# A change to a kernel

A Trainium2 kernel in raw Bass. Each change is traced through the code before it is run; then its result is given, and at the end why.

## The inputs

From the reference program:

~~~python
kernel_name = 'mk_prb_d1_jaxref_r8_7f3f34'
~~~

The reference program's inputs, by name, type and shape:

~~~text
L0_attn_X: float32 [8, 512, 128]
L0_attn_W_q: float32 [128, 128]
L0_attn_W_k: float32 [32, 128]
L0_attn_W_v: float32 [32, 128]
L0_attn_W_o: float32 [128, 128]
L0_ffn_centroids: float32 [8, 128]
L0_ffn_gamma: float32 [8, 128]
L0_ffn_beta: float32 [8, 128]
L0_ffn_W1: float32 [8, 512, 128]
L0_ffn_b1: float32 [8, 512]
L0_ffn_W2: float32 [8, 128, 512]
L0_ffn_b2: float32 [8, 128]
~~~

## The kernel

This version passes the check below. Parts that the changes do not touch are left out, as marked.

~~~python
from contextlib import ExitStack
import numpy as np
import concourse.bass as bass
from concourse import mybir
F32 = mybir.dt.float32
BF16 = mybir.dt.bfloat16
I32 = mybir.dt.int32
ALU = mybir.AluOpType
ACT = mybir.ActivationFunctionType
AX = mybir.AxisListType.X
P = 128
NB = 8
NI = 4
NK = NB * NI
S = 512
D = 128
NH = 16
NG = 4
NS = NB * NG
E = 8
F = 512
EPS = 1e-5
SCALE = 1.0 / float(np.sqrt(np.float32(8)))
NT = (NK * P + E * (P - 1)) // P
# ... lines 25 to 28 left out
K_LOW = 1177 + 512
KW = K_LOW + 128
# ... lines 31 to 50 stand in the diff
    return sum(not masked(m) for m in range(n))
def add(table, slot, item):
    table.setdefault(slot, []).append(item)
def plan():
# ... lines 55 to 67 stand in the diff
            if g == NG - 1:
                add(t["den"], W * n + W + HO + 7, b)
# ... lines 70 to 79 stand in the diff
        add(t["rope"], 3 if b == 2 else W * (b - 2) + 2, b)
    for b in range(1, NB):
        add(t["xnT"], 18 + 4 * (b - 1), b)
        add(t["rsc"], 20 + 4 * (b - 1), b)
    for b in range(NB):
        add(t["sq"], 19 + 4 * b, b)
    for i in range(12):
# ... lines 87 to 95 stand in the diff
        add(t["xrT"], s + 1, b)
# ... lines 97 to 137 stand in the diff
            return ctx.enter_context(nc.sbuf_tensor(name, shape, dt))
        def ps(name, shape, dt=F32):
            return ctx.enter_context(nc.psum_tensor(name, shape, dt))
        def dram(name, shape, dt=F32):
            return nc.dram_tensor(name, shape, dt, kind="Internal").ap()
        def sem(name):
            return ctx.enter_context(nc.semaphore(name))
        xs_d = dram("xs_d", (NT * P, XW))
# ... lines 146 to 152 stand in the diff
        idb = sb("idb", [P, P], BF16)
        trib = sb("trib", [P, P], BF16)
        oneb = sb("oneb", [P, P], BF16)
        lowb = sb("lowb", [P, P], BF16)
        cosT = cst[:, K_COS:K_COS + 256].rearrange("p (i c) -> p i c", i=NI)
        sinT = cst[:, K_SIN:K_SIN + 256].rearrange("p (i c) -> p i c", i=NI)
        wq = sb("wq", [P, P])
        wkv = sb("wkv", [P, 64])
        wo = sb("wo", [P, P])
# ... lines 162 to 165 left out
        rt = sb("rt", [P, NI, 64])
        xnT = sb("xnT", [P, S])
        xrT = sb("xrT", [P, S])
        qp = sb("qp", [P, 3, S], BF16)
# ... lines 170 to 186 stand in the diff
        rc = sb("rc", [P, 64])
        att = sb("att", [P, NI, D])
        rden = sb("rden", [P, NI, 4])
        attT = sb("attT", [P, 2, S])
# ... lines 191 to 196 left out
        sc = sb("sc", [P, NK, E])
# ... lines 198 to 202 left out
        cmpt = sb("cmpt", [P, NT, E])
        et = sb("et", [P, NT])
# ... lines 205 to 222 stand in the diff
        st_y = [sem(f"st_y{i}") for i in range(2)]
        st_x, st_out = sem("st_x"), sem("st_out")
        ld_yg = [sem(f"ld_yg{b}") for b in range(NB)]
        p_xrT, p_K, p_Q, p_V, p_xnT, p_rsc = (sem(n) for n in ("p_xrT", "p_K", "p_Q", "p_V", "p_xnT", "p_rsc"))
        p_mx, p_sc, p_mT, p_pv, p_wo = (sem(n) for n in ("p_mx", "p_sc", "p_mT", "p_pv", "p_wo"))
        p_Ot, p_aT, p_rt, p_xT, p_up, p_dn = (sem(n) for n in ("p_Ot", "p_aT", "p_rt", "p_xT", "p_up", "p_dn"))
        v_bn, v_ag, v_var, v_rcp, v_rs, v_n0 = (sem(n) for n in ("v_bn", "v_ag", "v_var", "v_rcp", "v_rs", "v_n0"))
        v_rope, v_sm0, v_nm2, v_rs2 = (sem(n) for n in ("v_rope", "v_sm0", "v_nm2", "v_rs2"))
        v_kr, v_k2, v_qr, v_q2, v_V, v_sc = (sem(n) for n in ("v_kr", "v_k2", "v_qr", "v_q2", "v_V", "v_sc"))
        v_mx, v_nm, v_rc, v_attn, v_acc, v_rden, v_att = (sem(n) for n in (
            "v_mx", "v_nm", "v_rc", "v_attn", "v_acc", "v_rden", "v_att"))
        v_rt, v_smx, v_oh, v_alpha, v_tot, v_rtm, v_pos, v_widx = (sem(n) for n in (
            "v_rt", "v_smx", "v_oh", "v_alpha", "v_tot", "v_rtm", "v_pos", "v_widx"))
        v_hT, v_tid, v_y, v_fin = (sem(n) for n in ("v_hT", "v_tid", "v_y", "v_fin"))
        a_sqrt, a_con, a_xrT, a_k0, a_k1, a_q0, a_q1 = (sem(n) for n in (
            "a_sqrt", "a_con", "a_xrT", "a_k0", "a_k1", "a_q0", "a_q1"))
        a_n, a_xnT, a_sq, a_ex, a_mT, a_O, a_xs = (sem(n) for n in ("a_n", "a_xnT", "a_sq", "a_ex", "a_mT", "a_O", "a_xs"))
# ... lines 240 to 305 stand in the diff
                e.dma_start(od[b][g], O[:, n % 2, :]).then_inc(st_o[n % 2], 16)
                if g == NG - 1:
# ... lines 308 to 310 left out
                    if b >= 1:
                        e.wait_ge(st_rd, 16 * b)
                    e.dma_start(rc[:, :], o[:, 8, :].rearrange("k (j t) -> k j t", t=64)).then_inc(ld_rc, 16)
# ... lines 314 to 316 left out
            def sums(b):
                e.wait_ge(v_rc, b + 1)
                e.dma_start(rd[b], rc[:, :]).then_inc(st_rd, 16)
                e.wait_ge(st_rd, 16 * (b + 1))
# ... lines 321 to 323 left out
                e.dma_start(den[:, :], src).then_inc(ld_den, 16)
# ... lines 325 to 329 left out
                e.dma_start(xt[t % 3], xs_d[t * P:t * P + P, :]).then_inc(ld_xt[t % 3], 16)
            load_x(0)
# ... lines 332 to 361 stand in the diff
                for n in at("od", s):
# ... lines 363 to 365 left out
            e.wait_ge(st_y[0], acted(NT - 1))
            e.wait_ge(st_y[1], acted(NT - 2))
            for b in range(NB):
                e.dma_start(xh[:, NI * b:NI * b + NI, 0:D],
                            ys_d[b * S:b * S + S, :].rearrange("(i p) d -> p i d", p=P)).then_inc(ld_yg[b], 16)
            for b in range(NB):
                if b == NB - 1:
                    e.wait_ge(v_acc, NB)
# ... lines 374 to 376 left out
            e.wait_ge(st_out, 16 * NB)
            e.wait_ge(zx, 16)
        def tensor_program(e):
            def claim(kind, i):
                m = emptied(kind, i)
                if m is not None:
                    e.wait_ge(*m)
                return bank(kind, i)
# ... lines 385 to 408 left out
            def project_q(b):
                o = claim("Q", b)
                e.wait_ge(a_xrT, b + 1)
                e.matmul(o[:, :], wq[:, :], xrT[:, :], start=True, stop=True).then_inc(p_Q, 1)
            def project_v(b):
                o = claim("V", b)
                e.wait_ge(a_xrT, b + 1)
                for i in range(NI):
# ... lines 417 to 437 stand in the diff
                o = claim("mT", n)[:, :].bitcast(BF16)
# ... lines 439 to 472 stand in the diff
                o = claim("wo", b)
                if b < NB - 1:
                    e.wait_ge(v_attn, b + 1)
                else:
                    e.wait_ge(a_aT, 1)
# ... lines 478 to 480 left out
            def turn_heads(n):
                q = n % 2
                o = claim("Ot", n)
                e.wait_ge(a_O, n + 1)
# ... lines 485 to 487 left out
            def turn_att():
                o = claim("aT", NB - 1)
                e.wait_ge(v_att, NG)
# ... lines 491 to 514 left out
            def tile_down(t, half):
# ... lines 516 to 519 left out
                e.wait_ge(a_h, 4 * t + 2 * half + 2)
# ... lines 521 to 525 left out
            e.wait_ge(l_c, 16)
            turn_r(0)
            e.wait_ge(l_w, 64)
            project_k(0)
            project_q(0)
            project_v(0)
            turn_n(0)
            router(0)
# ... lines 534 to 543 stand in the diff
                    turn_n(b)
                for b in at("rsc", s):
                    router(b)
                for i in at("route", s):
# ... lines 548 to 569 left out
        def vector_program(e):
# ... lines 571 to 611 left out
                e.tensor_tensor(kr[:, :], bank("K", b)[:, 0:P], kp[:, 0, :], ALU.subtract).then_inc(v_kr, 1)
# ... lines 613 to 619 left out
                e.tensor_tensor(qr[:, :], bank("Q", b)[:, :], qp[:, 0, :], ALU.subtract).then_inc(v_qr, 1)
# ... lines 621 to 623 left out
            def take_v(b):
                k0 = NI * (b % 3)
# ... lines 626 to 630 left out
                e.tensor_copy(V[:, k0:k0 + NI, :, 0:8],
                              bank("V", b)[:, 0:P].rearrange("p (i g d) -> p i g d", i=NI, g=NG)).then_inc(v_V, 1)
            def take_scores(b):
                e.wait_ge(p_rsc, b + 1)
                e.tensor_copy(sc[:, NI * b:NI * b + NI, :],
                              bank("rsc", b)[:, 0:NI * E].rearrange("p (i c) -> p i c", i=NI)).then_inc(v_sc, 1)
            def means(b):
                ks = slice(NI * b, NI * b + NI)
                if b == 0:
                    e.tensor_reduce(sm2[:, ks], xh[:, ks, 0:D], AX, ALU.add).then_inc(v_sm0, 1)
# ... lines 641 to 643 left out
                e.tensor_scalar(nm2[:, ks], sm2[:, ks], -1.0 / D, None, ALU.mult).then_inc(v_nm2, 1)
            def invert2():
                r = xh[:, :, C_RS]
                e.wait_ge(a_sq, NK)
                e.tensor_scalar(r, sq2[:, :], 1.0 / D, EPS, ALU.mult, ALU.add).then_inc(v_var, 1)
                e.wait_ge(a_sqrt, 3)
                e.reciprocal(r, r).then_inc(v_rcp, 1)
# ... lines 651 to 675 stand in the diff
                e.wait_ge(p_Ot, i + 1)
# ... lines 677 to 680 left out
                e.tensor_tensor(att[:, :, 32 * g:32 * g + 32].rearrange("p i (h d) -> p i h d", h=4), v[:, :, :, 0:8],
                                rden[:, :, :].unsqueeze(3).to_broadcast([P, NI, 4, 8]), ALU.mult).then_inc(v_att, 1)
            def mix(b):
                u = b % 2
                e.wait_ge(ld_att[u], 16 * (b // 2 + 1))
                e.wait_ge(ld_den, 16 * (b + 1))
                e.tensor_tensor(attT[:, u, :], attT[:, u, :], den[:, :], ALU.mult).then_inc(v_attn, 1)
            def accumulate(b):
# ... lines 689 to 693 left out
                e.tensor_tensor(xv, bank("wo", b)[:, :], xv, ALU.add).then_inc(v_acc, 1)
            def blend(b):
                e.wait_ge(ld_yg[b], 16)
                if b < NB - 1:
                    e.wait_ge(v_acc, b + 1)
                e.wait_ge(a_xs, NI * b + NI)
                for k in range(NI * b, NI * b + NI):
                    e.scalar_tensor_tensor(out=X[:, k, :], in0=xh[:, k, 0:D], scalar=alpha[:, k:k + 1], in1=X[:, k, :],
                                           op0=ALU.mult, op1=ALU.add).then_inc(v_fin, 1)
# ... lines 703 to 708 left out
                e.tensor_scalar(hT[:, t % 2, :], bank("xT", t)[:, 0:P], w[:, C_G:C_G + 1], w[:, C_B:C_B + 1], ALU.mult,
                                ALU.add).then_inc(v_hT, 1)
# ... lines 711 to 718 left out
                e.tensor_tensor(yt[:, t % 2, :], bank("dn", t)[:, 0:D], w[:, C_B2:C_B2 + D], ALU.add).then_inc(v_y, 1)
# ... lines 720 to 725 left out
            def route(i):
# ... lines 727 to 804 left out
            take_scores(0)
            for b in range(5, NB):
                stats(b)
            invert(1, NB, 2)
            for s in range(END + 30):
                for b in at("K", s - 2):
                    rest_k(b)
                for b in at("K", s - 4):
                    last_k(b)
                for b in at("Q", s - 2):
                    rest_q(b)
                for b in at("Q", s - 4):
# ... lines 817 to 839 left out
                if s == ROUTE + 2:
                    invert2()
                for b in at("den", s):
                    e.wait_ge(ld_rc, 16 * (b + 1))
                    e.reciprocal(rc[:, :], rc[:, :]).then_inc(v_rc, 1)
                for b in at("mix", s):
                    mix(b)
                if 0 <= s - (END + 9) < NB:
                    blend(s - (END + 9))
            accumulate(NB - 1)
        def scalar_program(e):
            def norm(b):
                if b == 1:
                    e.wait_ge(v_rs, 4)
                for k in range(NI * b, NI * b + NI):
                    e.activation(xh[:, k, 0:D], X[:, k, :], ACT.Identity, bias=nb1[:, k:k + 1], scale=rs1[:, k:k + 1],
                                 accum_out=sm2[:, k:k + 1]).then_inc(a_n, 1)
            def take_n(b):
# ... lines 858 to 860 left out
                e.activation(xnT[:, :], bank("xnT", b)[:, :], ACT.Copy).then_inc(a_xnT, 1)
            def take_r(b):
# ... lines 863 to 865 left out
                e.activation(xrT[:, :], bank("xrT", b)[:, :], ACT.Copy).then_inc(a_xrT, 1)
            def first_k(b):
                e.wait_ge(p_K, b + 1)
                if b >= 1:
                    e.wait_ge(st_k, 64 * b)
                e.activation(kp[:, 0, :], bank("K", b)[:, 0:P], ACT.Copy).then_inc(a_k0, 1)
            def second_k(b):
                e.wait_ge(v_kr, b + 1)
# ... lines 874 to 884 stand in the diff
                e.activation(qp[:, 1, :], qr[:, :], ACT.Copy).then_inc(a_q1, 1)
# ... lines 886 to 892 left out
            def residual(k):
                b = k // NI
                e.wait_ge(v_rs, 2 if b == 0 else 4)
                e.wait_ge(*normed(b))
# ... lines 897 to 916 stand in the diff
                e.wait_ge(p_pv, 4 * n + 4)
                if 2 <= n < NS - NG + 2:
# ... lines 919 to 925 stand in the diff
                e.activation(x[:, 0:D], x[:, 0:D], ACT.Identity, bias=x[:, C_NB:C_NB + 1],
                             scale=x[:, C_RS:C_RS + 1]).then_inc(a_xt, 1)
            def relu(t, half):
                w = wt[t % 3]
                if half == 0:
                    e.wait_ge(p_up, t + 1)
                    if t >= 2:
                        e.wait_ge(p_dn, t - 1)
                for c in (2 * half, 2 * half + 1):
                    e.activation(h1[:, t % 2, c, :], bank("up", t)[:, c * P:c * P + P], ACT.Relu,
                                 bias=w[:, C_B1 + c:C_B1 + c + 1]).then_inc(a_h, 1)
            e.wait_ge(v_var, 1)
            e.activation(rs1[:, 0:NI], rs1[:, 0:NI], ACT.Sqrt).then_inc(a_sqrt, 1)
            e.wait_ge(l_c, 16)
            for t, k in ((idb, K_ID), (trib, K_TRI), (oneb, K_ONE), (lowb, K_LOW)):
                e.activation(t[:, :], cst[:, k:k + P], ACT.Copy).then_inc(a_con, 1)
# ... lines 942 to 944 left out
            first_q(0)
            second_q(0)
            take_n(0)
# ... lines 948 to 962 stand in the diff
                    take_r(b)
                for b in at("K", s - 1):
                    first_k(b)
                for b in at("K", s - 3):
                    second_k(b)
                for b in at("Q", s - 1):
                    first_q(b)
                for b in at("Q", s - 3):
                    second_q(b)
                for n in at("mT", s - 1):
# ... lines 973 to 986 stand in the diff
                    e.wait_ge(p_wo, b - 1)
                    e.activation(attT[:, b % 2, :], bank("aT", b)[:, :], ACT.Copy).then_inc(a_aT, 1)
                for n, j in at("sc", s):
                    exp_unit(n, j)
                for b in at("norm", s):
                    norm(b)
                if s == ROUTE:
                    e.wait_ge(v_smx, 1)
                    e.activation(ea[:, :], smx[:, :], ACT.Exp, scale=-1.0).then_inc(a_al, 1)
                if s == ROUTE + 2:
# ... lines 997 to 1002 left out
        def gpsimd_program(e):
            def rope(b):
# ... lines 1005 to 1013 left out
                e.tensor_tensor(lo, xe, cosT, ALU.mult).then_inc(g_rope, 1)
                e.tensor_tensor(rt[:, :, :], xo, sinT, ALU.mult).then_inc(g_rope, 1)
                e.wait_ge(g_rope, c + 2)
                e.tensor_tensor(lo, lo, rt[:, :, :], ALU.subtract).then_inc(g_rope, 1)
                e.tensor_tensor(hi, xe, sinT, ALU.mult).then_inc(g_rope, 1)
                e.wait_ge(g_rope, c + 3)
# ... lines 1020 to 1029 stand in the diff
                if t == 0:
                    e.wait_ge(v_widx, 1)
                if t >= 3:
                    e.wait_ge(v_y, t - 2)
                e.indirect_dma_start(out=wt[t % 3], out_offset=None, in_=tab_d, in_offset=bass.IndirectOffsetOnAxis(
                    ap=widx[:, t:t + 1], axis=0)).then_inc(ld_wt[t % 3], 16)
            def scatter(k):
                if k == 0:
                    e.wait_ge(v_pos, 1)
                    e.wait_ge(zx, 16)
                    e.wait_ge(v_rs2, 1)
                    e.wait_ge(g_clr, 3)
                e.indirect_dma_start(out=xs_d, out_offset=bass.IndirectOffsetOnAxis(ap=posi[:, k:k + 1], axis=0),
                                     in_=xh[:, k, :], in_offset=None).then_inc(st_x, 16)
            def tile_out(t):
                e.wait_ge(v_y, t + 1)
# ... lines 1046 to 1050 left out
            e.memset(V[:, :, :, :], 1.0).then_inc(g_clr, 1)
            e.memset(xh[:, :, D + 3], 0.0).then_inc(g_clr, 1)
# ... lines 1053 to 1065 stand in the diff
                    weights(t)
                for k in at("scatter", s):
                    scatter(k)
# ... lines 1069 to 1076 left out
def kernel(**inputs):
# ... lines 1078 to 1099 left out
    cst[:, K_IE:K_IE + E] = np.arange(E)
    cst[:, K_IE8:K_IE8 + E] = np.arange(E) + 8
    cst[:, K_J:K_J + 32] = np.arange(32) * P
# ... lines 1103 to 1115 stand in the diff
        "cen": a["ffn_centroids"].T,
        "tab": tab.reshape(E * P, ROW),
# ... lines 1118 to 1128 left out
~~~

## The check

Each version is built for the chip and then run in the instruction-level simulator with its race detector on. The run must end, and the outputs must be finite and agree with the reference within bounds. A version can fail by a data race, a semaphore race, a deadlock, NaN or inf, wrong values, a read of memory that it has not written, or a refusal by the build. The simulator fills memory that was never written with NaN and refuses most reads of bytes that still belong to an earlier tile. The race detector takes semaphore waits and drains, with what follows from them, as order. Queue order serves between TensorE's matmuls and transposes, except in the row-tile case below; on another engine it does not order a compute instruction's write after an earlier compute instruction's read, whatever the distance. It also counts as data races, when nothing orders them, two engines on one PSUM bank and 32-partition quadrant, reads included; two matmuls from different row tiles of one tiling mode into one bank and quadrant; and two Pool instructions in which different Q7 cores both read or both write the same 16 partitions, the cores being counted from each operand's start partition. A wait on an engine's compute instruction covers its earlier compute instructions. Most reads of SBUF or PSUM bytes last written under another tensor's name are refused, padding included.

## Change 1, to the kernel above

~~~diff
--- before.py
+++ after.py
@@ -31,20 +31,34 @@
 XW = D + 4
 C_TOK, C_RS, C_NB = D, D + 1, D + 2
 NY = NK * P + NT * P
-MROW = 96
-MXU = [(3, [0]), (3, [1]), (3, [2]), (3, [3]), (2, [0]), (2, [1]), (2, [2]), (2, [3]), (1, [0, 1]), (1, [2, 3]),
-       (0, [0, 1, 2, 3])]
-MXC = [0, 1, 2, 3, 4, 5, 6, 7, 8, 10, 12, 16]
-SCU = [(0, [0]), (0, [1]), (0, [2]), (0, [3]), (1, [0]), (1, [1]), (1, [2]), (1, [3]), (2, [0, 1]), (2, [2, 3]),
-       (3, [0, 1, 2, 3])]
-SCJ = [4, 8, 10, 11]
-OFF = [0, 2048, 2048 + 1536, 2048 + 1536 + 1024]
-W = 11
-SO, PO, HO = 12, 21, 34
+QPART = [0, 0, 0, 1, 1, 2]
+KRUNS = [(0, 3), (24, 2), (40, 1)]
+ROWS = 48
+ROWSM = 50
+MXU = [(0, [(0, 3, 0)]), (1, [(0, 3, 0)]), (0, [(1, 3, 0)]), (1, [(1, 3, 0)]),
+       (0, [(0, 2, 0), (0, 0, 384)]), (1, [(0, 2, 0), (0, 0, 384)]),
+       (0, [(1, 2, 0), (1, 0, 384)]), (1, [(1, 2, 0), (1, 0, 384)]),
+       (0, [(0, 1, 0), (1, 1, 256)]), (1, [(0, 1, 0), (1, 1, 256)])]
+MXC = [0, 1, 2, 3, 4, 6, 8, 10, 12, 14, 16]
+SCU = [(1, [(0, 1, 0, 0)]), (0, [(0, 1, 0, 0)]), (1, [(1, 1, 0, 0)]), (0, [(1, 1, 0, 0)]),
+       (1, [(0, 1, 1, 0), (0, 1, 3, 384)]), (0, [(0, 1, 1, 0), (0, 1, 3, 384)]),
+       (1, [(1, 1, 1, 0), (1, 1, 3, 384)]), (0, [(1, 1, 1, 0), (1, 1, 3, 384)]),
+       (1, [(0, 2, 2, 0)]), (0, [(0, 2, 2, 0)])]
+SCO = [512, 0, 1536, 1024, 2560, 2048, 3584, 3072, 4608, 4096]
+NU = 10
+CUTS = [(4, 0), (8, 1), (8, 3), (10, 2)]
+CUT = [0, 1, 3, 2]
+LAST = 2
+W = 10
+SO, PO, HO = 12, 22, 30
+VO = [0, 1, 2, 1]
 M0, M1 = 4, 9
-ROUTE = 47
-TILES = 117
+ROUTE = 46
+TILES = 114
 END = W * NS + 11
+def prob(h, j):
+    o = 4096 + 512 * (h % 2) + 256 * (h // 2) if j == 2 else (2048 if j else 0) + 512 * h + (384 if j == 3 else 0)
+    return o, S - j * P
 def masked(n):
     return M0 <= n < M1
 def selects(n):
@@ -55,13 +69,13 @@
     t = {k: {} for k in ("norm rope xnT rsc sq xrT K Q V ops resid route weights scatter load xn in up dn out mx split "
                          "sc mT pv od den mix wo Ot aT").split()}
     for n in range(NS):
-        for j in range(11):
+        for j in range(NU):
             add(t["mx"], W * n + j, (n, j))
             add(t["sc"], W * n + W + SO + j, (n, j))
         add(t["split"], W * n + W - 1, n)
         add(t["mT"], W * n + W + 3, n)
-        for j in range(4):
-            add(t["pv"], W * n + W + PO + 3 * j, (n, j))
+        for j in (0, 1, 3, 2):
+            add(t["pv"], W * n + W + PO + VO[j], (n, j))
         b, g = n // NG, n % NG
         if b < NB - 1:
             add(t["od"], W * n + W + HO, n)
@@ -70,10 +84,10 @@
                 add(t["mix"], W * n + W + HO + 18, b)
                 add(t["wo"], W * n + W + HO + 22, b)
         else:
-            add(t["Ot"], W * n + W + PO + 11, n)
+            add(t["Ot"], W * n + W + PO + 8, n)
             if g == NG - 1:
-                add(t["aT"], W * n + W + PO + 13, b)
-                add(t["wo"], W * n + W + PO + 15, b)
+                add(t["aT"], W * n + W + PO + 10, b)
+                add(t["wo"], W * n + W + PO + 12, b)
     for b in range(3, NB):
         add(t["norm"], 2 * (b - 2), b)
     for b in range(2, NB):
@@ -87,9 +101,9 @@
         add(t["route"], ROUTE + i, i)
     for i in range(3):
         add(t["weights"], ROUTE + 14, i)
-        add(t["load"], ROUTE + 61, i)
+        add(t["load"], ROUTE + 60, i)
     for k in range(NK):
-        add(t["scatter"], ROUTE + 16 + int(1.4 * k), k)
+        add(t["scatter"], ROUTE + 16 + int(1.3 * k), k)
         add(t["resid"], 2 * W + W * k, k)
     for b in range(1, NB):
         s = W * (2 if b == 1 else 4 * b - 4)
@@ -97,41 +111,64 @@
         add(t["K"], s + 3, b)
         add(t["Q"], s + 5, b)
         add(t["V"], s + 7, b)
-        add(t["ops"], 34 if b == 1 else W * (4 * b - 2) + 2, b)
-    todo = []
+        add(t["ops"], 31 if b == 1 else W * (4 * b - 2) + 4, b)
+    tiles(t)
+    return t
+def misc_uses(t, first, last):
+    uses = []
+    def use(kind, s, after, items):
+        uses.extend((kind, i, s, s + after) for i in items)
+    for s in range(first, last):
+        use("wo", s, 1, t["wo"].get(s, []))
+        use("mT", s, 1, t["mT"].get(s, []))
+        use("xnT", s, 1, t["xnT"].get(s, []))
+        use("rsc", s, 1, t["rsc"].get(s, []))
+        use("rt", s, 5, [0 for i in t["route"].get(s, []) if i == 3])
+        for kind, after in (("xrT", 1), ("K", 2), ("Q", 2), ("V", 1)):
+            use(kind, s, after, t[kind].get(s, []))
+        use("xT", s, 1, t["in"].get(s, []))
+        use("dn", s, 2, [i for i, half in t["dn"].get(s, []) if half == 0])
+        use("up", s, 3, [i for i, half in t["up"].get(s, []) if half == 0])
+        use("pv", s, VO[LAST] + 1, [n for n, j in t["pv"].get(s, []) if j == 0])
+        use("Ot", s, 1, t["Ot"].get(s, []))
+        use("aT", s, 1, t["aT"].get(s, []))
+    return uses
+def assign(uses, patient):
+    held, got = [(-9, None)] * 3, {}
+    for kind, i, s, out in uses:
+        m = min(range(3), key=lambda m: held[m][0])
+        if held[m][0] >= s and not patient:
+            return None
+        got[kind, i] = (m, held[m][1])
+        held[m] = (out, (kind, i))
+    return got
+def tiles(t):
+    pace = (END - TILES) / (5 * NT + 3)
+    s, n = TILES, 0
+    add(t["xn"], TILES - 4, 0)
     for i in range(NT + 1):
-        if i < NT:
-            todo.append([("in", i)] + ([("xn", i + 1)] if i + 1 < NT else []))
-        if i > 0:
-            todo += [[("dn", (i - 1, 0))], [("dn", (i - 1, 1))]]
-        if i < NT:
-            todo += [[("up", (i, 0))], [("up", (i, 1))]]
-        if i > 0:
-            todo.append([("out", i - 1)])
-    add(t["xn"], TILES - 4, 0)
-    for i, items in enumerate(todo):
-        for kind, item in items:
-            add(t[kind], TILES + (END - TILES) * i // (len(todo) + 1), item)
-    return t
+        for kind, item, size in (("in", i, 1), ("dn", i - 1, 2), ("up", i, 2)):
+            if not 0 <= item < NT:
+                continue
+            s = max(s, TILES + int(pace * n))
+            while True:
+                for half in range(size):
+                    add(t[kind], s + half, item if size == 1 else (item, half))
+                if assign(misc_uses(t, s - 12, s + 12), False):
+                    break
+                for half in range(size):
+                    t[kind][s + half].pop()
+                s += 1
+            if kind == "in" and i + 1 < NT:
+                add(t["xn"], s, i + 1)
+            if kind == "dn":
+                add(t["out"], s + 3, item)
+            s, n = s + size, n + size
 PLAN = plan()
+FIRST = [(kind, 0, -1, -1) for kind in ("xrT", "K", "Q", "V", "xnT", "rsc")]
+PLACE = assign(FIRST + misc_uses(PLAN, 0, END + 30), True)
 def at(kind, slot):
     return PLAN[kind].get(slot, [])
-def misc_uses():
-    uses = [("xrT", 0), ("K", 0), ("Q", 0), ("V", 0), ("xnT", 0), ("rsc", 0)]
-    for s in range(END + 30):
-        uses += [("wo", b) for b in at("wo", s)]
-        uses += [("mT", n) for n in at("mT", s)]
-        uses += [("xnT", b) for b in at("xnT", s)] + [("rsc", b) for b in at("rsc", s)]
-        uses += [("rt", 0) for i in at("route", s) if i == 3]
-        for kind in ("xrT", "K", "Q", "V"):
-            uses += [(kind, b) for b in at(kind, s)]
-        uses += [("xT", t) for t in at("in", s)]
-        uses += [("dn", t) for t, h in at("dn", s) if h == 0]
-        uses += [("up", t) for t, h in at("up", s) if h == 0]
-        uses += [("Ot", n) for n in at("Ot", s)] + [("aT", b) for b in at("aT", s)]
-    return uses
-USES = misc_uses()
-PLACE = {u: i for i, u in enumerate(USES)}
 def build(nc, X_d, wq_d, wkv_d, wo_d, cen_d, tab_d, cst_d, pad_d, blank_d, out_d):
     with ExitStack() as ctx:
         def sb(name, shape, dt=F32):
@@ -146,7 +183,6 @@
         ys_d = dram("ys_d", (NY, D))
         od = [dram(f"od{b}", (NG, P, S)) for b in range(NB)]
         rd = [dram(f"rd{b}", (P, 64)) for b in range(NB)]
-        qd = [dram(f"qd{b}", (3, P, S), BF16) for b in range(NB)]
         kd = [dram(f"kd{b}", (3, 32, S), BF16) for b in range(NB)]
         cst = sb("cst", [P, KW])
         idf = cst[:, K_ID:K_ID + P]
@@ -170,17 +206,17 @@
         kp = sb("kp", [P, 3, P], BF16)
         qr = sb("qr", [P, S])
         kr = sb("kr", [P, P])
-        Qop = sb("Qop", [P, 2, NH, S], BF16)
+        Qop = sb("Qop", [P, 2, NH // 2, S], BF16)
         Kop = sb("Kop", [P, 2, NG, S], BF16)
         V = sb("V", [P, 3 * NI, NG, 32])
-        PT = [sb(f"PT{i}", [P, 4 * 1280]) for i in range(2)]
+        PT = [sb(f"PT{i}", [P, NU * 512]) for i in range(2)]
         st1 = sb("st1", [P, NK, 6])
         mv1 = sb("mv1", [P, NK, 2])
         sm2, nm2, sq2 = (sb(n, [P, NK]) for n in ("sm2", "nm2", "sq2"))
         junk = sb("junk", [P, NI, D])
         rs1, nb1, rp1 = (sb(n, [P, NK]) for n in ("rs1", "nb1", "rp1"))
-        mx = sb("mx", [P, 2, 4, NI])
-        nm = sb("nm", [P, 2, 2, 4, NI], BF16)
+        mx = sb("mx", [P, 2, 2, 2, NI])
+        nm = sb("nm", [P, 2, 2, 2, 2, NI], BF16)
         mT = sb("mT", [32, 2, P], BF16)
         O = sb("O", [P, 2, S])
         den = sb("den", [P, S])
@@ -205,18 +241,16 @@
         posf = sb("posf", [P, NK])
         posi = sb("posi", [P, NK], I32)
         widx = sb("widx", [P, NT], I32)
-        MX = [ps(f"MX{i}", [P, 512]) for i in range(2)]
+        MX = [ps(f"MX{i}", [P, 512]) for i in range(3)]
         SC = [ps(f"SC{i}", [P, 512]) for i in range(2)]
-        PV = ps("PV", [P, 512])
         MI = [ps(f"MI{i}", [P, 512]) for i in range(3)]
         l_x = [sem(f"l_x{b}") for b in range(NB)]
-        l_c, l_w, zx, g_clr = sem("l_c"), sem("l_w"), sem("zx"), sem("g_clr")
+        l_c, l_w, zx, g_clr, ld_q0 = sem("l_c"), sem("l_w"), sem("zx"), sem("g_clr"), sem("ld_q0")
         l_pad = [sem(f"l_pad{u}") for u in range(2)]
-        ld_q0 = [sem(f"ld_q0{a}") for a in range(3)]
         ld_op = [sem(f"ld_op{u}") for u in range(2)]
         ld_m = [sem(f"ld_m{q}") for q in range(2)]
         ld_att = [sem(f"ld_att{u}") for u in range(2)]
-        ld_rc, ld_den, st_rd, st_k, st_q = sem("ld_rc"), sem("ld_den"), sem("st_rd"), sem("st_k"), sem("st_q")
+        ld_rc, ld_den, st_rd, st_k = sem("ld_rc"), sem("ld_den"), sem("st_rd"), sem("st_k")
         st_o = [sem(f"st_o{q}") for q in range(2)]
         ld_wt = [sem(f"ld_wt{i}") for i in range(3)]
         ld_xt = [sem(f"ld_xt{i}") for i in range(3)]
@@ -240,66 +274,70 @@
         a_al, a_xt, a_h, a_aT = (sem(n) for n in ("a_al", "a_xt", "a_h", "a_aT"))
         g_rope, g_mask = sem("g_rope"), sem("g_mask")
         def bank(kind, i):
-            return MI[PLACE[kind, i] % 3]
+            return MI[PLACE[kind, i][0]]
         def emptied(kind, i):
-            k = PLACE[kind, i] - 3
-            if k < 0:
+            before = PLACE[kind, i][1]
+            if before is None:
                 return None
-            was, j = USES[k]
+            was, j = before
             if was in ("up",):
                 return a_h, 4 * j + 4
             if was in ("Ot",):
                 return v_att, j - (NS - NG) + 1
             return {"xrT": a_xrT, "K": v_kr, "Q": v_qr, "V": v_V, "xnT": a_xnT, "rsc": v_sc, "wo": v_acc, "mT": a_mT,
-                    "rt": v_rtm, "xT": v_hT, "dn": v_y, "aT": a_aT}[was], j + 1
+                    "rt": v_rtm, "xT": v_hT, "dn": v_y, "pv": a_O, "aT": a_aT}[was], j + 1
         def normed(b):
             return (v_n0, 4) if b == 0 else (a_n, 4 * b)
         def roped(b):
             return (v_rope, 6) if b == 0 else (g_rope, 6 * b)
         def scored(b, g):
-            return 11 * (NG * b + g) + 11
+            return NU * (NG * b + g) + NU
         def probs(n, j):
-            return (a_ex, 11 * n + SCJ[j]) if masked(n) else (g_mask, 4 * selects(n) + j + 1)
+            c = CUT[j]
+            return (a_ex, NU * n + CUTS[c][0]) if masked(n) else (g_mask, 4 * selects(n) + c + 1)
+        def loaded(b):
+            return 16 * (18 * (b // 2 + 1) - (6 if b % 2 == 0 else 0))
         def acted(t):
             return 16 * (t // 2 + 1)
         def sync_program(e):
             def load_x(b):
                 e.dma_start(X[:, NI * b:NI * b + NI, :], X_d[b].rearrange("(i p) d -> p i d", p=P)).then_inc(l_x[b], 16)
             def load_pad(u):
-                e.dma_start(Kop[72:P, u, :, :].bitcast(F32).rearrange("p g s -> p (g s)"),
-                            pad_d[:, 0:1024]).then_inc(l_pad[u], 16)
-                e.dma_start(Qop[72:P, u, :, :].bitcast(F32).rearrange("p h s -> p (h s)"),
-                            pad_d[:, 1024:5120]).then_inc(l_pad[u], 16)
+                for par in range(2):
+                    e.dma_start(Kop[64 * par + ROWS:64 * par + ROWSM, u, :, :].bitcast(F32).rearrange("p g s -> p (g s)"),
+                                pad_d).then_inc(l_pad[u], 16)
             def store_k(b):
                 e.wait_ge(v_k2, b + 1)
                 for c in range(NI):
                     e.dma_start(kd[b].rearrange("a n t -> n a t")[:, :, c * P:c * P + P],
                                 kp[32 * c:32 * c + 32, :, :]).then_inc(st_k, 16)
-            def first_q(a):
-                for j in range(3):
-                    e.dma_start(Qop[24 * j + 8 * a:24 * j + 8 * a + 8, 0, :, :], qp[:, a, :]).then_inc(ld_q0[a], 16)
+            def part_q(u, a):
+                for r, part in enumerate(QPART):
+                    if part == a:
+                        for o in (0, 64):
+                            e.dma_start(Qop[o + 8 * r:o + 8 * r + 8, u, :, :], qp[o:o + 64, a, :]).then_inc(ld_op[u], 16)
             def operands(b):
                 u = b % 2
                 k = kd[b].rearrange("a (d g) t -> (a d) (g t)", d=8)
-                q = qd[b].rearrange("a (d h) t -> (a d) (h t)", d=8)
                 ko = Kop[:, u, :, :].rearrange("p g t -> p (g t)")
-                qo = Qop[:, u, :, :].rearrange("p h t -> p (h t)")
                 e.wait_ge(st_k, 64 * (b + 1))
-                e.wait_ge(st_q, 16 * b)
+                e.wait_ge(v_q2, b + 1)
                 if b >= 2:
                     e.wait_ge(p_sc, scored(b - 2, NG - 1))
-                for j in range(3):
-                    for o, i, n in ((24 * j, 8 * j, 24 - 8 * j), (24 * j + 24 - 8 * j, 0, 8 * j)):
-                        if n:
-                            e.dma_start(ko[o:o + n, :], k[i:i + n, :]).then_inc(ld_op[u], 16)
-                    e.dma_start(qo[24 * j:24 * j + 24, :], q).then_inc(ld_op[u], 16)
+                for o in (0, 64):
+                    for r, m in KRUNS:
+                        e.dma_start(ko[o + r:o + r + 8 * m, :], k[0:8 * m, :]).then_inc(ld_op[u], 16)
+                for a in range(3):
+                    part_q(u, a)
             def max_rows(n):
                 b, g, u, q = n // NG, n % NG, n // NG % 2, n % 2
                 e.wait_ge(a_mT, n + 1)
                 if b >= 2:
                     e.wait_ge(p_sc, scored(b - 2, g))
-                e.dma_start(Qop[MROW:MROW + 2, u, 4 * g:4 * g + 4, :].rearrange("p h (i s) -> p (h i) s", s=P),
-                            mT[:, q, :]).then_inc(ld_m[q], 16)
+                for par in range(2):
+                    rows = Qop[64 * par + ROWS:64 * par + ROWSM, u, 2 * g:2 * g + 2, :]
+                    e.dma_start(rows.rearrange("p r (i s) -> p (r i) s", s=P),
+                                mT[16 * par:16 * par + 16, q, :]).then_inc(ld_m[q], 16)
             def heads(n):
                 b, g, u = n // NG, n % NG, n // NG % 2
                 e.wait_ge(a_O, n + 1)
@@ -332,30 +370,25 @@
             e.dma_start(cst[:, :], cst_d).then_inc(l_c, 16)
             for t, s in ((wkv, wkv_d), (wq, wq_d), (cen, cen_d), (wo, wo_d)):
                 e.dma_start(t[:, :], s).then_inc(l_w, 16)
+            load_pad(0)
+            load_pad(1)
             for b in range(1, NB):
                 load_x(b)
-            load_pad(0)
             store_k(0)
             e.wait_ge(a_q1, 1)
-            first_q(1)
+            part_q(0, 1)
             e.wait_ge(v_q2, 1)
-            first_q(2)
-            load_pad(1)
+            part_q(0, 2)
             e.dma_start(xs_d, blank_d).then_inc(zx, 16)
             for s in range(END + 1):
                 for n in at("mT", s - 1):
                     max_rows(n)
                 for b in at("K", s - 4):
                     store_k(b)
-                for b in at("Q", s - 4):
-                    e.wait_ge(v_q2, b + 1)
-                    e.dma_start(qd[b].rearrange("a n t -> n a t"), qp[:, :, :]).then_inc(st_q, 16)
                 for t in at("in", s - 1):
                     if t + 3 < NT:
                         load_tile(t + 3)
                 for b in at("ops", s):
-                    if b == 1:
-                        e.wait_ge(l_pad[1], 32)
                     operands(b)
                 for t in at("load", s):
                     load_tile(t)
@@ -417,21 +450,19 @@
                     t = e.matmul(o[:, i * 32:i * 32 + 32], xrT[:, i * P:i * P + P], wkv[:, 32:64], start=True, stop=True)
                 t.then_inc(p_V, 1)
             def max_unit(n, j):
-                b, g, u, k = n // NG, n % NG, n // NG % 2, 11 * n + j
-                i, hs = MXU[j]
-                w = (i + 1) * P
+                b, g, u, k = n // NG, n % NG, n // NG % 2, NU * n + j
+                par, blocks = MXU[j]
+                half = slice(64 * par, 64 * par + ROWS)
                 if g == 0 and j == 0:
-                    e.wait_ge(ld_op[u], 80 if b == 0 else 80 + 128 * (b // 2) if u == 0 else 128 * (b // 2 + 1))
-                    if b < 2:
-                        e.wait_ge(l_pad[u], 32)
+                    e.wait_ge(ld_op[u], loaded(b))
                     if b == 0:
-                        for a in range(3):
-                            e.wait_ge(ld_q0[a], 48)
-                if k >= 2:
-                    e.wait_ge(v_mx, 16 * ((k - 2) // 11) + MXC[(k - 2) % 11 + 1])
-                for c, h in enumerate(hs):
-                    t = e.matmul(MX[k % 2][:, c * w:c * w + w], Qop[0:MROW, u, 4 * g + h, i * P:i * P + P],
-                                 Kop[0:MROW, u, g, 0:w], start=True, stop=True)
+                        e.wait_ge(ld_q0, 96)
+                if k >= 3:
+                    e.wait_ge(v_mx, 16 * ((k - 3) // NU) + MXC[(k - 3) % NU + 1])
+                for r, i, o in blocks:
+                    w = (i + 1) * P
+                    t = e.matmul(MX[k % 3][:, o:o + w], Qop[half, u, 2 * g + r, i * P:i * P + P], Kop[half, u, g, 0:w],
+                                 start=True, stop=True)
                 t.then_inc(p_mx, 1)
             def turn_max(n):
                 q = n % 2
@@ -439,34 +470,41 @@
                 e.wait_ge(v_nm, 2 * n + 2)
                 if n == 0:
                     e.wait_ge(a_con, 4)
-                e.transpose(o[0:32, 0:P], nm[:, q, :, :, :].rearrange("p a h i -> p (a h i)"), idb[:, :]).then_inc(p_mT, 1)
+                e.transpose(o[0:32, 0:P], nm[:, q, :, :, :, :].rearrange("p o a r i -> p (o a r i)"),
+                            idb[:, :]).then_inc(p_mT, 1)
             def score_unit(n, j):
-                b, g, u, q, k = n // NG, n % NG, n // NG % 2, n % 2, 11 * n + j
-                i, hs = SCU[j]
-                w = S - i * P
-                o = SC[k % 2][:, 0:w * len(hs)].rearrange("p (h s) -> p h s", s=w)
+                b, g, u, q, k = n // NG, n % NG, n // NG % 2, n % 2, NU * n + j
+                par, blocks = SCU[j]
+                half = slice(64 * par, 64 * par + ROWSM)
                 if j == 0:
-                    e.wait_ge(ld_m[q], 16 * (n // 2 + 1))
+                    e.wait_ge(ld_m[q], 32 * (n // 2 + 1))
+                    if g == 0 and b < 2:
+                        e.wait_ge(l_pad[u], 32)
                 if k >= 2:
                     e.wait_ge(a_ex, k - 1)
-                t = e.matmul(o, Kop[:, u, g, i * P:i * P + P], Qop[:, u, 4 * g + hs[0]:4 * g + hs[0] + len(hs), i * P:S],
-                             start=True, stop=not masked(n), skip_group_check=masked(n))
+                for c, (r, m, i, o) in enumerate(blocks):
+                    w = S - i * P
+                    t = e.matmul(SC[k % 2][:, o:o + m * w].rearrange("p (h s) -> p h s", s=w),
+                                 Kop[half, u, g, i * P:i * P + P], Qop[half, u, 2 * g + r:2 * g + r + m, i * P:S],
+                                 start=(c == 0), stop=not masked(n), skip_group_check=True)
                 if masked(n):
-                    t = e.matmul(o[:, :, 0:P], idb[:, :], lowb[:, :].unsqueeze(1).to_broadcast([P, len(hs), P]),
-                                 start=False, stop=True, skip_group_check=True)
+                    for r, m, i, o in blocks:
+                        w = S - i * P
+                        t = e.matmul(SC[k % 2][:, o:o + m * w].rearrange("p (h s) -> p h s", s=w)[:, :, 0:P], idb[:, :],
+                                     lowb[:, :].unsqueeze(1).to_broadcast([P, m, P]), start=False, stop=True,
+                                     skip_group_check=True)
                 t.then_inc(p_sc, 1)
             def value_unit(n, j):
-                b, g, q, w = n // NG, n % NG, n % 2, S - j * P
+                b, g, q = n // NG, n % NG, n % 2
                 e.wait_ge(*probs(n, j))
                 if j == 0:
                     if g == 0:
                         e.wait_ge(v_V, b + 1)
-                    if n >= 1:
-                        e.wait_ge(a_O, n)
+                    claim("pv", n)
                 for h in range(4):
-                    t = e.matmul(PV[32 * h:32 * h + 32, j * P:S], V[:, NI * (b % 3) + j, g, :],
-                                 PT[q][:, OFF[j] + h * w:OFF[j] + h * w + w], start=(j == 0), stop=(j == 3),
-                                 skip_group_check=True)
+                    o, w = prob(h, j)
+                    t = e.matmul(bank("pv", n)[32 * h:32 * h + 32, j * P:S], V[:, NI * (b % 3) + j, g, :], PT[q][:, o:o + w],
+                                 start=(j == 0), stop=(j == LAST), skip_group_check=True)
                 t.then_inc(p_pv, 1)
             def product(b):
                 u = b % 2
@@ -534,10 +572,12 @@
             for s in range(END + 30):
                 for b in at("wo", s):
                     product(b)
-                for n, j in at("mx", s):
-                    max_unit(n, j)
-                for n, j in at("sc", s):
-                    score_unit(n, j)
+                if s % 2 == 0:
+                    for r in (s, s + 1):
+                        for n, j in at("mx", r):
+                            max_unit(n, j)
+                        for n, j in at("sc", r):
+                            score_unit(n, j)
                 for n in at("mT", s):
                     turn_max(n)
                 for b in at("xnT", s):
@@ -651,25 +691,25 @@
                 e.wait_ge(v_rcp, 3)
                 e.tensor_tensor(xh[:, :, C_NB], nm2[:, :], r, ALU.mult).then_inc(v_rs2, 1)
             def max_unit(n, j):
-                q, k = n % 2, 11 * n + j
-                i, hs = MXU[j]
-                w = (i + 1) * P
+                q, k = n % 2, NU * n + j
+                par, blocks = MXU[j]
                 e.wait_ge(p_mx, k + 1)
                 if j == 0 and n >= 2:
                     e.wait_ge(v_nm, 2 * n - 2)
-                for c, h in enumerate(hs):
-                    o = MX[k % 2][:, c * w:c * w + w]
+                for r, i, c in blocks:
+                    w = (i + 1) * P
+                    o = MX[k % 3][:, c:c + w]
                     e.tensor_tensor_reduce(o, o, cst[:, K_MASK + S - w:K_MASK + S], 1.0, -3e38, ALU.add, ALU.max,
-                                           mx[:, q, h, i:i + 1]).then_inc(v_mx, 1)
+                                           mx[:, q, par, r, i:i + 1]).then_inc(v_mx, 1)
             def split_max(n):
                 q = n % 2
                 e.wait_ge(v_mx, 16 * n + 16)
                 if n >= 2:
                     e.wait_ge(p_mT, n - 1)
-                e.tensor_scalar(nm[:, q, 0, :, :], mx[:, q, :, :], -1.0, None, ALU.mult).then_inc(v_nm, 1)
+                e.tensor_scalar(nm[:, q, :, 0, :, :], mx[:, q, :, :, :], -1.0, None, ALU.mult).then_inc(v_nm, 1)
                 e.wait_ge(v_nm, 2 * n + 1)
-                e.scalar_tensor_tensor(out=nm[:, q, 1, :, :], in0=mx[:, q, :, :], scalar=-1.0, in1=nm[:, q, 0, :, :],
-                                       op0=ALU.mult, op1=ALU.subtract).then_inc(v_nm, 1)
+                e.scalar_tensor_tensor(out=nm[:, q, :, 1, :, :], in0=mx[:, q, :, :, :], scalar=-1.0,
+                                       in1=nm[:, q, :, 0, :, :], op0=ALU.mult, op1=ALU.subtract).then_inc(v_nm, 1)
             def divide(n):
                 g, i = n % NG, n - (NS - NG)
                 v = bank("Ot", n)[:, :].rearrange("p (i h c) -> p i h c", i=NI, h=4)
@@ -874,11 +914,10 @@
                 e.activation(kp[:, 1, :], kr[:, :], ACT.Copy).then_inc(a_k1, 1)
             def first_q(b):
                 e.wait_ge(p_Q, b + 1)
+                if b >= 1:
+                    e.wait_ge(ld_op[(b - 1) % 2], loaded(b - 1))
                 if b == 1:
-                    for a in range(3):
-                        e.wait_ge(ld_q0[a], 48)
-                if b >= 2:
-                    e.wait_ge(st_q, 16 * (b - 1))
+                    e.wait_ge(ld_q0, 96)
                 e.activation(qp[:, 0, :], bank("Q", b)[:, :], ACT.Copy).then_inc(a_q0, 1)
             def second_q(b):
                 e.wait_ge(v_qr, b + 1)
@@ -897,20 +936,16 @@
                 e.activation(X[:, k, :], X[:, k, :], ACT.Identity, bias=nb1[:, k:k + 1],
                              scale=rp1[:, k:k + 1]).then_inc(a_xs, 1)
             def exp_unit(n, j):
-                q, k = n % 2, 11 * n + j
-                i, hs = SCU[j]
-                w = S - i * P
-                o = OFF[i] + hs[0] * w
+                q, k = n % 2, NU * n + j
                 e.wait_ge(p_sc, k + 1)
                 if j == 0 and n >= 2:
                     e.wait_ge(p_pv, 4 * (n - 1))
-                e.activation(PT[q][:, o:o + w * len(hs)], SC[k % 2][:, 0:w * len(hs)], ACT.Exp,
-                             scale=SCALE).then_inc(a_ex, 1)
+                e.activation(PT[q][:, SCO[j]:SCO[j] + 512], SC[k % 2][:, :], ACT.Exp, scale=SCALE).then_inc(a_ex, 1)
             def take_max(n):
                 q = n % 2
                 e.wait_ge(p_mT, n + 1)
                 if n >= 2:
-                    e.wait_ge(ld_m[q], 16 * (n // 2))
+                    e.wait_ge(ld_m[q], 32 * (n // 2))
                 e.activation(mT[:, q, :], bank("mT", n)[:, :].bitcast(BF16)[0:32, 0:P], ACT.Copy).then_inc(a_mT, 1)
             def take_heads(n):
                 q = n % 2
@@ -919,7 +954,7 @@
                     e.wait_ge(st_o[q], 16 * (n // 2))
                 elif n >= 2:
                     e.wait_ge(p_Ot, n - 2 - (NS - NG) + 1)
-                e.activation(O[:, q, :], PV[:, :], ACT.Copy).then_inc(a_O, 1)
+                e.activation(O[:, q, :], bank("pv", n)[:, :], ACT.Copy).then_inc(a_O, 1)
             def norm_tile(t):
                 x = xt[t % 3]
                 e.wait_ge(ld_xt[t % 3], 16 * (t // 3 + 1))
@@ -948,15 +983,20 @@
             k0 = kd[0].rearrange("a (d g) t -> (a d) (g t)", d=8)
             ko = Kop[:, 0, :, :].rearrange("p g t -> p (g t)")
             e.wait_ge(st_k, 64)
-            for j in range(3):
-                for o, i, n in ((24 * j, 8 * j, 24 - 8 * j), (24 * j + 24 - 8 * j, 0, 8 * j)):
-                    if n:
-                        e.dma_start(ko[o:o + n, :], k0[i:i + n, :]).then_inc(ld_op[0], 16)
+            for o in (0, 64):
+                for r, m in KRUNS:
+                    e.dma_start(ko[o + r:o + r + 8 * m, :], k0[0:8 * m, :]).then_inc(ld_op[0], 16)
             e.wait_ge(v_var, 2)
             e.activation(rs1[:, NI:NK], rs1[:, NI:NK], ACT.Sqrt).then_inc(a_sqrt, 1)
             norm(1)
             norm(2)
             for s in range(END + 30):
+                for t, half in at("up", s - 2):
+                    if half == 1:
+                        relu(t, 1)
+                for t, half in at("up", s - 1):
+                    if half == 1:
+                        relu(t, 0)
                 for b in at("xnT", s - 1):
                     take_n(b)
                 for b in at("xrT", s - 1):
@@ -973,14 +1013,8 @@
                     take_max(n)
                 for b in at("sq", s - 1):
                     squares(b)
-                for t, half in at("up", s - 1):
-                    if half == 1:
-                        relu(t, 0)
-                for t, half in at("up", s - 2):
-                    if half == 1:
-                        relu(t, 1)
                 for n, j in at("pv", s - 1):
-                    if j == 3:
+                    if j == LAST:
                         take_heads(n)
                 for b in at("aT", s - 1):
                     e.wait_ge(p_aT, 1)
@@ -1020,10 +1054,11 @@
                 e.tensor_tensor(rt[:, :, :], xo, cosT, ALU.mult).then_inc(g_rope, 1)
                 e.wait_ge(g_rope, c + 5)
                 e.tensor_tensor(hi, hi, rt[:, :, :], ALU.add).then_inc(g_rope, 1)
-            def mask(n, i):
-                w = S - i * P
-                blk = PT[n % 2][:, OFF[i]:OFF[i] + 4 * w].rearrange("p (h s) -> p h s", s=w)[:, :, 0:P]
-                e.wait_ge(a_ex, 11 * n + SCJ[i])
+            def mask(n, units, j):
+                o, w = (4096, 256) if j == 2 else (prob(0, j)[0], 512)
+                o, w = o // P, w // P
+                blk = PT[n % 2].rearrange("p (k s) -> p k s", s=P)[:, o:o + 3 * w + 1:w, :]
+                e.wait_ge(a_ex, NU * n + units)
                 e.affine_select(out=blk, in_=blk, compare_op=ALU.is_ge, fill=0.0, base=0, pattern=[[0, 4], [1, P]],
                                 channel_multiplier=-1).then_inc(g_mask, 1)
             def weights(t):
@@ -1053,13 +1088,15 @@
             e.wait_ge(l_c, 16)
             e.tensor_copy(xh[:, :, C_TOK], cst[:, K_TOK:K_TOK + NK]).then_inc(g_clr, 1)
             e.wait_ge(a_q0, 1)
-            for j in range(3):
-                e.dma_start(Qop[24 * j:24 * j + 8, 0, :, :], qp[:, 0, :]).then_inc(ld_q0[0], 16)
+            for r in range(3):
+                for o in (0, 64):
+                    e.dma_start(Qop[o + 8 * r:o + 8 * r + 8, 0, :, :], qp[o:o + 64, 0, :]).then_inc(ld_q0, 16)
             rope(1)
             for s in range(END + 30):
                 for n, j in at("sc", s):
-                    if not masked(n) and j + 1 in SCJ:
-                        mask(n, SCJ.index(j + 1))
+                    for units, keys in CUTS:
+                        if not masked(n) and j + 1 == units:
+                            mask(n, units, keys)
                 for b in at("rope", s):
                     rope(b)
                 for t in at("weights", s):
@@ -1103,13 +1140,13 @@
     cst[:, K_T:K_T + NT] = np.arange(NT)
     cst[:, K_P] = p
     cst[:, K_TOK:K_TOK + NK] = np.arange(NK)[None, :] * P + p[:, None]
-    pad = np.zeros((P - 72, 5120), f32)
-    pad[MROW - 72:MROW - 70, 0:1024].view(np.uint32)[:] = 0x3F803F80
+    pad = np.zeros((2, 1024), f32)
+    pad.view(np.uint32)[:] = 0x3F803F80
     blank = np.zeros((NT * P, XW), f32)
     blank[:, C_TOK] = NK * P + np.arange(NT * P)
     arrays = {
         "X": a["attn_X"],
-        "wq": a["attn_W_q"].reshape(NH, 8, D).transpose(2, 1, 0).reshape(D, P),
+        "wq": a["attn_W_q"].reshape(NH // 2, 2, 8, D).transpose(3, 1, 2, 0).reshape(D, P),
         "wkv": np.concatenate([a["attn_W_k"].reshape(NG, 8, D).transpose(2, 1, 0).reshape(D, 32),
                                a["attn_W_v"].T], axis=1),
         "wo": a["attn_W_o"].T,
~~~

### Trace

1. The diff, hunk by hunk.
- Constants: `MXU`, `SCU`, `SCO`, `CUTS`, `QPART`, `KRUNS` replace the 96-row layout with two 48-row halves at partitions 0 and 64. W goes from 11 to 10, TILES to 114, so END = 331.
- plan(): 10 units per group, values in the order 0, 1, 3, 2, and tile work placed by a new `tiles(t)`.
- `misc_uses`/`assign`: three MI banks now also hold "pv". `PLACE` stores (bank, previous user).
- Buffers: Qop halves, `qd`/`st_q` go, MX has 3 banks, PV goes, `ld_q0` becomes one semaphore.
- sync: pads, part_q, operands, max_rows. PE: max, score and value units, issued in pairs of slots.
- DVE: max and split views. ACT: waits, exp, relu moved to the front. Pool: mask and first-q loads.
- Host: `pad` is [2,1024], and wq columns are ordered (parity, d, pair).

2. Do the head numbers agree? The wq column is 64*par + 8*d + rr with head = 2*rr + par. part_q copies qp[o:o+64] as (d, rr) into 8 rows of 8 pairs. Score unit 0 is par 1, r 0, hence h = 1, and `SCO[0]` = 512 = prob(1,0). Unit 4 covers h = 1 with j = 1 at 2560 and j = 3 at 2944, as prob gives. Unit 8 puts h = 1 and 3 at 4608 and 4864, again as prob gives. The mask for j = 2 takes 128-blocks 32, 34, 36, 38, and for j = 3 takes 19, 23, 27, 31. All agree.

3. Do the DMA counts agree? For b = 0, ld_op[0] gets 6 K copies (ACT), 4 from part_q(0,1) and 2 from part_q(0,2). That is 12, and loaded(0) = 16*(18-6) = 192. `ld_q0` gets 6 copies = 96. For b = 1 it is 6+12 = 18; for b = 2 the total is 30 = 36-6. ld_m gets two copies per n, so 32*(n//2+1). l_pad gets 32. operands(b) waits for `v_q2` and `p_sc`, so increments of a later block come after the waits on the earlier one. Closed.

4. Are all rows written before they are read? Max units read rows 0:48 and 64:112, filled by KRUNS (24+16+8 rows) and six 8-row Q runs. Scores add rows 48:50 and 112:114: Kop from pad (l_pad waited for b < 2), Qop from max_rows (ld_m waited). nm is ordered (o, a, r, i), so mT[16*par:16*par+16] lands as two rows of 8 blocks. Closed.

5. Can different row tiles meet in one bank? MX[k%3] mixes parities over time, but unit k waits for v_mx of all blocks of k-3. NU is even, so SC[0] always gets parity 1 and SC[1] parity 0, and both blocks of a unit share a tile. `start=(c == 0)` clears the bank once, and the second block meets clear bits on other columns. The masked add through `idb` uses all 128 rows, which is another tiling mode, not another row tile of the same one. PSUM totals 3+2+3 = 8 banks.

6. Does the first placement close? The six FIRST uses go xrT→0, K→1, Q→2, and then V, xnT, rsc all to bank 0, since ties pick bank 0. turn_n(0) waits v_V 1 and router(0) waits a_xnT 1. take_scores(0) is printed after the unseen DVE preamble, and nothing printed makes take_v depend on xnT. No cycle is shown.

7. Where does `tiles` put the work? A use holds a bank over [s, out]: xT 2 slots, dn 3, up 4, mT 2, pv 4, wo 2, K 3, Q 3, V 2, xrT 2. `if held[m][0] >= s and not patient` refuses a fourth overlap, and `s += 1` pushes the tile item later. NT = 5112//128 = 39. There is no upper bound on s.
Fixed load: pv at 10n+32 holds slots 2..5 of each decade, mT slots 3 and 4. For b = 4..7, xrT, K, Q, V start at 121, 123, 125, 127 and every 40 later. wo comes at 132, 172, 212, 252, 292, 332. So 123..125 are full (pv, mT, K, Q), and 133 is full (pv, mT, wo).

8. First trips. in0 114, up0 115, in1 117, dn0 118. up1 would go at 120, but it holds four slots, and 123..125 are full, so it goes to 126. in2 128, dn1 129. up2 is blocked by 133 and goes to 134. in3 136, in4 141, dn3 143 (142 is full), in5 147, in6 154 (152 and 153 blocked), in7 159, dn6 160. up7 is pushed to 166, in8 168. The state of 128 recurs at 168, so each 40 slots take six tiles while K blocks come: in14 208, in20 248.

9. Last trips. in21 256, in22 261, in23 267, in24 274, in25 279, in26 285, in27 290. dn26 goes to 294, past the full slot 293. in28 298, in29 305, in30 310, in31 316, in32 321, in33 327, up33 330. in34 must avoid 332 and 333 and lands at 334. Tiles 34 to 38 remain when slot 334 is reached, and each takes at least 5 slots. dn37 and dn38 therefore come after 345, against the intended 331.

10. Does anything depend on the tiles being done by then? DVE runs `if 0 <= s - (END + 9) < NB: blend(s - (END + 9))`, so blend(0) is issued at slot 340, and it waits `ld_yg[0]`, 16. sync starts those loads only after `e.wait_ge(st_y[0], acted(NT - 1))` and `st_y[1]`. The stores behind them come from tile_out, which waits `v_y, t + 1`. v_y is incremented by DVE after the dn matmul of that tile, which PE issues after slot 340 for tile 37. The DVE read is keyed on that plan slot (its loop line is left out, but the data cannot exist earlier in PE order). In-order DVE stands at blend(0) and never reaches that v_y increment: blend → ld_yg → st_y → v_y → DVE behind blend.

11. A second break in the same place: sync's loop is `for s in range(END + 1)` and loads tile t+3 from `at("in", s - 1)`, so only for in slots up to 330. in34 at 334 and in35 later never issue load_tile(37) and load_tile(38). norm_tile waits `ld_xt[t % 3]` at 16*(t // 3 + 1), which then never arrives for tile 37. The old plan spread tile items proportionally, always inside END, so it had neither problem.

12. Remaining places. aT's release asks a_aT ≥ 8 although one increment exists. After aT at 352 only wo(7) at 354 claims a bank, and whether it follows aT depends on the late tile uses; the hang of step 10 comes first. relu moved earlier in ACT's slot keeps half 0 before half 1 of the same tile.

13. Weighing: layouts, counts and row tiles close. The placement by bank occupancy overruns END by more than ten slots, and both the DVE blend and the sync loop are tied to END. This is fixed by the plan on every schedule. The forecast is a hang near the end of the run.

Verdict before the run: it deadlocks (chance of passing: 13 in 100).

### Result

The version deadlocked.

~~~text
DeadlockException: Deadlock detected!
simulate(): machine quiescent with 5 timeline(s) still parked — deadlock:
  Core 0: DVE waits for SP, SP waits for PL, PL waits for DVE.
  Core 0: DVE is stuck at I-5836 (EventSemaphore, just before kernel.py:741): ld_yg0 (Sem137) is 0 and must be >= 16. SP I-657 (DMACopy, kernel.py:402) would add 16, but comes 1 instruction after I-656, where SP is stuck.
  Core 0: SP is stuck at I-656 (EventSemaphore, just before kernel.py:402): st_y0 (Sem133) is 272 and must be >= 320. PL I-8167 (DMACopy, kernel.py:1082) would add 16, but comes 2 instructions after I-8164, where PL is stuck; 1 more instruction would add to it. What has yet to be added would bring it only to 304.
  Core 0: PL is stuck at I-8164 (EventSemaphore, just before kernel.py:1082): v_y (Sem195) is 34 and must be >= 35. DVE I-5862 (TensorTensor, kernel.py:759) would add 1, but comes 19 instructions after I-5836, where DVE is stuck; 3 more instructions would add to it.
  Core 0: PE is stuck at I-4047 (EventSemaphore, just before kernel.py:549): v_att (Sem184) is 2 and must be >= 3. DVE I-5845 (TensorTensor, kernel.py:721) would add 1, but comes 7 instructions after I-5836, where DVE is stuck; 1 more instruction would add to it.
  Core 0: ACT is stuck at I-7414 (EventSemaphore, just before kernel.py:970): p_up (Sem160) is 35 and must be >= 36. PE I-4061 (Matmult, kernel.py:549) would add 1, but comes 12 instructions after I-4047, where PE is stuck; 3 more instructions would add to it.
~~~

## Trying a fix

Steps 7 to 11 found this fault: `ld_yg0`, `st_y0` at 272 of 320 and `v_y` at 34 of 35 are its blend, store and tile_out links. The repair tried here is to fit 39 tiles before END; `held[m][0] >= s` refuses a bank released in slot `s` itself.

~~~diff
--- before.py
+++ after.py
@@ -138,5 +138,5 @@
     for kind, i, s, out in uses:
         m = min(range(3), key=lambda m: held[m][0])
-        if held[m][0] >= s and not patient:
+        if held[m][0] > s and not patient:
             return None
         got[kind, i] = (m, held[m][1])
~~~

Counting again without the release slot, the last `in` is at 320, `up` at 323, `dn` at 326 and `out` at 329, all before END and the blends. A claim in slot `s` may now wait for a reader issued in slot `s`, as up0 at 115 already does for the `v_hT` of in0 at 114. Each `wo` finds a bank released earlier. The risk is an unprinted DVE or Pool order that makes such a same-slot release wait for PE, or a later fault at the tail. Chance of passing: 77 in 100.

The patched version passed the check.

The run confirms that the tail fits before `END` and that releases in a claim's own slot close; it was not run on a chip. The patch cures the fault and gives up only the planner's slot of margin. The forecast's example, up0 at 115 waiting for `v_hT`, rests on left-out lines and is no claim on a bank: by hand, up0 takes the bank that the `mT` use of slot 113 held, and only the data of tile 0 can make it wait for `v_hT`. The count before the run was also off at its end: the last `dn` takes slots 325 and 326, so the last `out` is at 328, not 329. `tiles` still has no bound, and `emptied` still asks `a_aT` for `j + 1` = 8 against one increment.

## Why change 1 failed

An engine that waits for work queued behind its own wait never proceeds. That follows from the code and the message. Before the change, proportional placement kept every tile item inside `END`. The Trainium skill's PSUM page calls the VectorE queue strict FIFO, so a chip would hang too.

The trace in hindsight. The forecast was right. Step 10 decided it, resting on the slots of steps 7 to 9, which recount correctly; the left-out DVE loop line is borne out by I-5862 lying behind I-5836.

Step 12 is false in "only wo(7) at 354 claims a bank": by hand `up` 37 (354), `in` 38 (356), `dn` 37 (357) and `up` 38 (359) claim there or later too. `up` 37 would take aT's bank and wait for an eighth increment of a_aT: a second permanent wait, not run. In the patched version the tile claims end at 325, so nothing reuses aT's bank and its run ended.

Step 1 is false in "max, score and value units, issued in pairs of slots": only `mx` and `sc` are.

Step 11's missing loads hold by the code (not run). In the patched version every `in` slot lies inside sync's loop.

To carry over. When a greedy placement without an upper bound replaces a proportional plan, compute the slot of the last item and compare it with every loop limit and every consumer tied to the old end, especially one on the in-order engine that still has to produce.
